# A change to a kernel

A Trainium2 kernel in raw Bass. Each change is traced through the code before it is run; then its result is given, and at the end why.

## The inputs

From the reference program:

~~~python
kernel_name = 'mk_recurrent_d1_jaxref_r4_cfdb0b'
_drawn_inputs = setup_inputs
def setup_inputs(seed: int=0):
    np.random.seed(seed)
    _w = jnp.asarray
    def _L0_attn_setup():
        import jax, jax.numpy as jnp
        import numpy as np
        B, T, D, H = (4, 512, 256, 16)
        HD = D // H
        def l2_norm(x, eps=1e-12):
            return x / jnp.maximum(jnp.linalg.norm(x, axis=-1, keepdims=True), eps)
        key = jax.random.key(seed)
        ks = jax.random.split(key, 11)
        std = 0.02
        w = lambda k, shape: jax.random.normal(k, shape, jnp.float32) * std
        return dict(x=jax.random.normal(ks[0], (B, T, D), jnp.float32), Wq=w(ks[1], (D, D)), Wk=w(ks[2], (D, D)), Wv=w(ks[3], (D, D)), Wgamma=w(ks[4], (D, H)), Wf1=w(ks[5], (D, HD)), Wf2=w(ks[6], (HD, D)), Wog1=w(ks[7], (D, HD)), Wog2=w(ks[8], (HD, D)), norm_w=jnp.ones((D,), jnp.float32), Wo=w(ks[9], (D, D)))
    _L0_attn_in = _L0_attn_setup()
    def _L0_ffn_setup():
        import jax, jax.numpy as jnp
        import numpy as np
        B, S, D = (2, 512, 256)
        E, K, DFF = (8, 2, 4 * 256)
        EPS_GATE = 1e-08
        EPS_LN = 1e-05
        key = jax.random.key(seed)
        ks = jax.random.split(key, 4)
        scaled = lambda k, shape, fan: jax.random.normal(k, shape, jnp.float32) / np.sqrt(fan).astype(np.float32)
        return {'x': jax.random.normal(ks[0], (B, S, D), jnp.float32), 'Wg': scaled(ks[1], (D, E), D), 'bg': jnp.zeros((E,), jnp.float32), 'W1': scaled(ks[2], (E, D, DFF), D), 'b1': jnp.zeros((E, DFF), jnp.float32), 'W2': scaled(ks[3], (E, DFF, D), DFF), 'b2': jnp.zeros((E, D), jnp.float32), 'gamma': jnp.ones((D,), jnp.float32), 'beta': jnp.zeros((D,), jnp.float32)}
    _L0_ffn_in = _L0_ffn_setup()
    _d = {'L0_attn_x': _L0_attn_in['x'], 'L0_attn_Wq': _L0_attn_in['Wq'], 'L0_attn_Wk': _L0_attn_in['Wk'], 'L0_attn_Wv': _L0_attn_in['Wv'], 'L0_attn_Wgamma': _L0_attn_in['Wgamma'], 'L0_attn_Wf1': _L0_attn_in['Wf1'], 'L0_attn_Wf2': _L0_attn_in['Wf2'], 'L0_attn_Wog1': _L0_attn_in['Wog1'], 'L0_attn_Wog2': _L0_attn_in['Wog2'], 'L0_attn_norm_w': _L0_attn_in['norm_w'], 'L0_attn_Wo': _L0_attn_in['Wo'], 'L0_ffn_Wg': _L0_ffn_in['Wg'], 'L0_ffn_bg': _L0_ffn_in['bg'], 'L0_ffn_W1': _L0_ffn_in['W1'], 'L0_ffn_b1': _L0_ffn_in['b1'], 'L0_ffn_W2': _L0_ffn_in['W2'], 'L0_ffn_b2': _L0_ffn_in['b2'], 'L0_ffn_gamma': _L0_ffn_in['gamma'], 'L0_ffn_beta': _L0_ffn_in['beta']}
    _x0 = _d['L0_attn_x']
    _d['L0_attn_x'] = jax.random.normal(jax.random.fold_in(jax.random.key(seed), 1), (8, 512, 256), dtype=_x0.dtype)
    del _x0
    return _d
def setup_inputs(seed=0):
    import zlib
    import numpy as np
    out = dict(_drawn_inputs(seed))
    spreads = {'L0_attn_norm_w': (1.0, 0.2),
     'L0_ffn_bg': (0.0, 0.1),
     'L0_ffn_b1': (0.0, 0.365),
     'L0_ffn_b2': (0.0, 0.1),
     'L0_ffn_gamma': (1.0, 0.2),
     'L0_ffn_beta': (0.0, 0.404)}
    factors = {'L0_attn_Wgamma': 8.0,
     'L0_attn_Wf1': 8.0,
     'L0_attn_Wf2': 8.0,
     'L0_attn_Wog1': 8.0,
     'L0_attn_Wog2': 8.0}
    for name, (base, spread) in spreads.items():
        noise = np.random.default_rng([zlib.crc32(name.encode()), seed]).standard_normal(out[name].shape)
        drawn = base * np.exp(spread * noise) if base else spread * noise
        out[name] = jnp.asarray(drawn.astype(out[name].dtype))
    for name, factor in factors.items():
        out[name] = (out[name] * factor).astype(out[name].dtype)
    return out
~~~

## The kernel

This version passes the check below. Parts that the changes do not touch are left out, as marked.

~~~python
from contextlib import ExitStack
import concourse.bass as bass
from concourse import mybir
F32 = mybir.dt.float32
ALU = mybir.AluOpType
ACT = mybir.ActivationFunctionType
AX = mybir.AxisListType
P = 128
B, T, D = 8, 512, 256
H, HD = 16, 16
E, DFF = 8, 1024
KC = D // P
FC = DFF // P
NT = B * T // P
NTB = T // P
REC = 5 * HD
A_, F_, K_, Q_, V_ = (HD * n for n in range(5))
MT = 256
MH = MT // P
NM = (2 * B * T - E) // MT + E
RING = 16
NP = RING // 2
NCH = T // RING
ROW = HD + 1
PREP = 8
CHAIN = 10
EPS = 1e-5
ZR = 3
ZP = NM * MT // NT // ZR
RS = 4
OB = 6
SL = 4
FR = 16
XW = D + 1
HEAD = 4
WOVEN = NCH - 4
LAG = 5
STATS = ((0, 4), (4, 8), (8, 16), (16, 24), (24, 32))
NORMS = tuple((q, q + 4) for q in range(0, NT - 4, 4)) + ((NT - 4, NT - 1), (NT - 1, NT))
GM = 8
def build(nc, x, wq, wk, wv, wgamma, wf1, wf2, wog1, wog2, norm_w, wo,
          wg, bg, w1, b1, w2, b2, gamma, beta, out):
    ctx = ExitStack()
    with ctx:
        def sb(name, shape):
            return ctx.enter_context(nc.sbuf_tensor(name, shape, F32))
        def ps(name, shape):
            return ctx.enter_context(nc.psum_tensor(name, shape, F32))
        def sem(name):
            return ctx.enter_context(nc.semaphore(name))
        rec_d = nc.dram_tensor("rec_d", [NCH, RING, B, H, REC], F32, kind="Internal").ap()
        xs_d = nc.dram_tensor("xs_d", [NM * MT, XW], F32, kind="Internal").ap()
        y_d = nc.dram_tensor("y_d", [NM * MT, D], F32, kind="Internal").ap()
        og_d = nc.dram_tensor("og_d", [NT, P, D], F32, kind="Internal").ap()
        o_d = nc.dram_tensor("o_d", [NCH, RING, B, D], F32, kind="Internal").ap()
        x_acc = sb("x_acc", [P, NT, XW])
        ident = sb("ident", [P, P])
        tri = sb("tri", [P, P])
        ones = sb("ones", [P, P])
        zero = sb("zero", [ZP, ZR * XW])
# ... lines 61 to 66 left out
        wts = sb("wts", [P, 2 * 2 * KC * DFF])
# ... lines 68 to 71 left out
        b1_sb = sb("b1_sb", [P, E * FC])
        b2_sb = sb("b2_sb", [1, E, D])
        bg_bc = sb("bg_bc", [P, E])
        gam_bc = sb("gam_bc", [P, D])
        bet_bc = sb("bet_bc", [P, D])
        stats = sb("stats", [P, NT, 6])
        nmean = sb("nmean", [P, NT])
        var = sb("var", [P, NT])
        rstd = sb("rstd", [P, NT])
        shift = sb("shift", [P, NT])
        lt = sb("lt", [P, 3, GM])
        neghalf = sb("neghalf", [P, NT])
        logits = sb("logits", [P, NT, E])
        gw = sb("gw", [P, 5, NT, E])
# ... lines 86 to 102 left out
        xg = [work[:, o2 + n * MH * XW:o2 + (n + 1) * MH * XW].rearrange("p (s d) -> p s d", s=MH) for n in range(2)]
        o3 = o2 + 2 * MH * XW
        ysb = [work[:, o3 + n * MH * D:o3 + (n + 1) * MH * D].rearrange("p (s d) -> p s d", s=MH) for n in range(2)]
# ... lines 106 to 114 left out
        etab = ctx.enter_context(nc.sbuf_tensor("etab", [P, NM], mybir.dt.int32))
        slot = sb("slot", [P, NT, 2])
        idx = ctx.enter_context(nc.sbuf_tensor("idx", [P, 2 * NT], mybir.dt.uint32))
        ysum = sb("ysum", [P, NT])
        ynm = sb("ynm", [P, NT])
        ysq = sb("ysq", [P, NT])
        yrs = sb("yrs", [P, NT])
        ysh = sb("ysh", [P, NT])
        junk = sb("junk", [P, 2, D])
        szg = sb("szg", [P, SL, D])
        rbh = sb("rbh", [P, 2, RING, REC])
        state = sb("state", [P, 2, HD, HD])
        decayed = sb("decayed", [P, HD, HD])
# ... lines 128 to 134 left out
        psA = [ps(f"psA{n}", [P, 512]) for n in range(2)]
        psB = [ps(f"psB{n}", [P, 512]) for n in range(2)]
        psF = [ps(f"psF{n}", [P, 512]) for n in range(2)]
        psT = [ps(f"psT{n}", [P, 512]) for n in range(2)]
# ... lines 139 to 147 left out
        s_c = sem("s_c")
        s_pool0 = sem("s_pool0")
# ... lines 150 to 186 left out
        s_zero = sem("s_zero")
        s_gate1 = sem("s_gate1")
        s_idx = sem("s_idx")
# ... lines 190 to 194 left out
        s_xg = [sem(f"s_xg{n}") for n in range(2)]
        s_xgT = sem("s_xgT")
        s_xgs = sem("s_xgs")
        s_yd = [sem(f"s_yd{n}") for n in range(2)]
        s_h = sem("s_h")
        s_hb = sem("s_hb")
        s_y = sem("s_y")
        s_ys = sem("s_ys")
        s_first = [sem(f"s_first{n}") for n in range(2)]
        s_both = [sem(f"s_both{n}") for n in range(2)]
        s_sum = sem("s_sum")
        s_ynm = sem("s_ynm")
        s_sq = sem("s_sq")
        s_yp = sem("s_yp")
        s_yr = sem("s_yr")
        s_yn = sem("s_yn")
        s_zm = sem("s_zm")
        s_z = sem("s_z")
        s_sz = sem("s_sz")
        s_g2 = sem("s_g2")
        s_rb = [sem(f"s_rb{n}") for n in range(2)]
        s_prep = sem("s_prep")
# ... lines 217 to 241 left out
        o_r = o_d.rearrange("n t b d -> n b t d")
        xs_z = xs_d.rearrange("(n p r) d -> n p (r d)", p=ZP, r=ZR)
        xs_v = xs_d.rearrange("(t s p) d -> t p s d", s=MH, p=P)
        y_v = y_d.rearrange("(t s p) d -> t p s d", s=MH, p=P)
        w1_v = w1.rearrange("e (c p) n -> e p c n", p=P)
        w2_v = w2.rearrange("e (m p) n -> e p m n", p=P)
        N_W, N_C = 10, 7
        block = ctx.enter_context(nc.Block())
        def per_tile(eng, step, s=2):
            for n in range(s):
                step(n, n, True, False)
            with eng.Fori(1, NT // s - 1) as turn:
                for u in range(s):
                    step(turn * s + u, u, False, False)
            for n in range(NT - s, NT):
                step(n, n % s, False, True)
        @block.sync
        def _(sp):
            def load_x(g):
                for n in range(*STATS[g]):
                    sp.dma_start(x_acc[:, n, 0:D], x_v[n]).then_inc(s_x[g], 16)
            load_x(0)
            for n, w in enumerate((wf1, wog1)):
# ... lines 265 to 267 left out
            for w, lo, hi in ((wv, 0, D), (wgamma, D, D + H), (wg, D + H, D + H + E)):
                sp.dma_start(w_vgg[:, :, lo:hi], w.rearrange("(c p) n -> p c n", p=P)).then_inc(s_w, 16)
            sp.wait_ge(s_pool0, 1)
            for n, w in enumerate((wf2, wog2)):
                sp.dma_start(w_up[n * HD:(n + 1) * HD, n * D:(n + 1) * D], w).then_inc(s_w, 16)
            sp.dma_start(bg_bc[:, :], bg.partition_broadcast(P)).then_inc(s_w, 16)
            for g in range(1, len(STATS)):
                load_x(g)
            sp.dma_start(wo_sb[:, :, :], wo.rearrange("(c p) n -> p c n", p=P)).then_inc(s_c, 16)
            for c in range(KC):
                sp.dma_start(nw[:, c:c + 1], norm_w.rearrange("(p a) -> p a", a=1)[c * P:(c + 1) * P]).then_inc(s_c, 16)
            sp.dma_start(b1_rows[:, :], b1.rearrange("e (m p) -> (e m) p", p=P)).then_inc(s_c, 16)
            sp.dma_start(b2_sb[:, :, :], b2.rearrange("(a e) n -> a e n", a=1)).then_inc(s_c, 16)
            sp.dma_start(gam_bc[:, :], gamma.partition_broadcast(P)).then_inc(s_c, 16)
            sp.dma_start(bet_bc[:, :], beta.partition_broadcast(P)).then_inc(s_c, 16)
            sp.wait_ge(s_pool0, 2)
            def spill(n):
                u4 = n % RS
                sp.wait_ge(s_og, n + 1)
                sp.dma_start(og_d[n], ogs[:, u4, :]).then_inc(s_ogd[u4], 16)
                sp.wait_ge(s_rec, n + 1)
                sp.wait_ge(s_f, n + 1)
                sp.wait_ge(s_v, n + 1)
                sp.dma_start(rec_w[n], rec[:, u4, :, :].rearrange("p h c -> p (h c)")).then_inc(s_recd[u4], 16)
            def load_chunk(c, u):
                sp.dma_start(rbh[:, u, :, :], rec_r[c]).then_inc(s_rb[u], 16)
            def store_chunk(c):
                sp.dma_start(o_w[c], obh[:, c % OB, :, :]).then_inc(s_od[c % OB], 16)
            def next_chunk(c):
                sp.wait_ge(s_o, (c + 1) * NP)
                sp.wait_ge(s_recd[(c + 2) % RS], 16 * ((c + 2) // RS + 1))
                load_chunk(c + 2, c % 2)
            for n in range(NT):
                spill(n)
                if n < 2:
                    sp.wait_ge(s_recd[n % RS], 16)
                    load_chunk(n, n)
                sp.dma_start(xs_z[n], zero[:, :]).then_inc(s_zero, 16)
                done, at = divmod(n - HEAD + 1, NP)
                if at == 0 and done > 0:
                    next_chunk(done - 1)
# ... lines 309 to 311 left out
                next_chunk(c)
                store_chunk(c)
            for u in range(2):
                sp.wait_ge(s_yd[u], 16 * ((NM + 1 - u) // 2))
            for u in range(RS):
                sp.wait_ge(s_ogd[u], 16 * (NT // RS))
            def fetch(n):
                sp.wait_ge(s_od[n % OB], 16 * (n // OB + 1))
                if n >= FR:
                    sp.wait_ge(s_oT, n - FR + 1)
                if n >= SL:
                    sp.wait_ge(s_mul, n - SL + 1)
                sp.dma_start(f_on[:, n % FR, :], o_r[n]).then_inc(s_fl[n % SL], 16)
                sp.dma_start(fog[:, n % SL, :], og_d[n]).then_inc(s_fl[n % SL], 16)
            def fetch_x(n):
                if n >= SL:
                    sp.wait_ge(s_out[n % SL], 16 * (n // SL))
                sp.dma_start(fx[:, n % SL, :], x_v[n]).then_inc(s_xl[n % SL], 16)
            def store(n):
                sp.wait_ge(s_res, n + 1)
                sp.dma_start(out_v[n], fx[:, n % SL, :]).then_inc(s_out[n % SL], 16)
            for n in range(2):
                fetch(n)
# ... lines 335 to 354 left out
            for u in range(SL):
                sp.wait_ge(s_out[u], 16 * (NT // SL))
        @block.gpsimd
        def _(pool):
            pool.memset(w_up[:, :], 0.0).then_inc(s_pool0, 1)
            pool.memset(zero[:, :], 0.0).then_inc(s_pool0, 1)
            pool.memset(ident[:, :], 0.0).then_inc(s_id, 1)
            pool.memset(tri[:, :], 1.0).then_inc(s_id, 1)
            pool.memset(ones[:, :], 1.0).then_inc(s_id, 1)
            pool.memset(neghalf[:, :], -0.5).then_inc(s_id, 1)
            for row, first, step in ((down8, E, -1), (thr, 0, MT), (tidx, 0, 1)):
                pool.iota(row[:, :], [[step, row.shape[1]]], base=first, channel_multiplier=0,
                          allow_small_or_imprecise_dtypes=True).then_inc(s_id, 1)
            pool.wait_ge(s_id, 7)
            pool.affine_select(out=ident[:, :], in_=ident[:, :], compare_op=ALU.not_equal, fill=1.0,
                               base=0, pattern=[[-1, P]], channel_multiplier=1).then_inc(s_id, 1)
            pool.affine_select(out=tri[:, :], in_=tri[:, :], compare_op=ALU.is_gt, fill=0.0,
                               base=0, pattern=[[1, P]], channel_multiplier=-1).then_inc(s_id, 1)
            def scales(g):
                lo, hi = STATS[g]
                pool.wait_ge(s_var, g + 1)
                pool.tensor_tensor(rstd[:, lo:hi], var[:, lo:hi], neghalf[:, lo:hi], ALU.pow).then_inc(s_pr, 1)
                pool.wait_ge(s_pr, g + 1)
                pool.tensor_tensor(shift[:, lo:hi], nmean[:, lo:hi], rstd[:, lo:hi], ALU.mult).then_inc(s_rstd, hi - lo)
            def factors(n, u, first, last):
                pool.wait_ge(s_f2, n + 1)
                pool.wait_ge(s_gam, n + 1)
                pool.tensor_tensor(f2[:, u, :].rearrange("p (h c) -> p h c", h=H), f2[:, u, :].rearrange("p (h c) -> p h c", h=H),
                                   gam[:, u, :].unsqueeze(2).broadcast_to([P, H, HD]), ALU.mult).then_inc(s_fg, 1)
                pool.wait_ge(s_ss, n + 1)
                pool.tensor_scalar(ssm[:, u, :], ss[:, u, :], 1e-24, None, ALU.max).then_inc(s_ssm, 1)
                pool.wait_ge(s_ssm, n + 1)
                if not first:
                    pool.wait_ge(s_kn, n - 1)
                pool.tensor_tensor(rinv[:, u, :], ssm[:, u, :], neghalf[:, 0:H], ALU.pow).then_inc(s_ng, 1)
# ... lines 390 to 393 left out
                scales(n + 2)
            for n in range(3, NT):
                factors(n, n % 2, False, False)
            pool.wait_ge(s_zero, 16 * NT)
            pool.wait_ge(s_slot, 2)
            pool.wait_ge(s_xn, NT)
            pool.wait_ge(s_gate1, 1)
            pool.tensor_copy(idx[:, :], slot[:, :, :].rearrange("p t c -> p (t c)")).then_inc(s_idx, 1)
            pool.wait_ge(s_idx, 1)
            def scatter(n, c):
                pool.indirect_dma_start(xs_d, bass.IndirectOffsetOnAxis(idx[:, 2 * n + c:2 * n + c + 1], 0),
                                        x_acc[:, n, :], None).then_inc(s_sc, 16)
            for n in range(NT):
                scatter(n, 0)
            pool.wait_ge(s_sc, 16 * NT)
            pool.tensor_copy(x_acc[:, :, D], gs[:, 4, :]).then_inc(s_idx, 1)
            pool.wait_ge(s_idx, 2)
            for n in range(NT):
                scatter(n, 1)
            pool.wait_ge(s_sc, 32 * NT)
            for u in range(2):
                pool.wait_ge(s_yd[u], 16 * ((NM + 1 - u) // 2))
            def gather_first(g):
                for n in range(g * GM, (g + 1) * GM):
                    pool.indirect_dma_start(x_acc[:, n, 0:D], None, y_d,
                                            bass.IndirectOffsetOnAxis(idx[:, 2 * n:2 * n + 1], 0)).then_inc(s_first[g % 2], 16)
            def gather_second(g):
                pool.wait_ge(s_first[g % 2], 16 * GM * (g // 2 + 1))
                for n in range(g * GM, (g + 1) * GM):
                    pool.indirect_dma_start(x_acc[:, n, 0:D], None, y_d,
                                            bass.IndirectOffsetOnAxis(idx[:, 2 * n + 1:2 * n + 2], 0),
                                            compute_op=ALU.add).then_inc(s_both[g % 2], 16)
            def spreads(g):
                lo, hi = g * GM, (g + 1) * GM
                pool.wait_ge(s_sq, hi)
                pool.tensor_scalar(ysq[:, lo:hi], ysq[:, lo:hi], 1.0 / D, EPS, ALU.mult, ALU.add).then_inc(s_yp, 1)
                pool.wait_ge(s_yp, 2 * g + 1)
                pool.tensor_tensor(yrs[:, lo:hi], ysq[:, lo:hi], neghalf[:, lo:hi], ALU.pow).then_inc(s_yp, 1)
                pool.wait_ge(s_yp, 2 * g + 2)
                pool.wait_ge(s_ynm, g + 1)
                pool.tensor_tensor(ysh[:, lo:hi], ynm[:, lo:hi], yrs[:, lo:hi], ALU.mult).then_inc(s_yr, 1)
            def affine(n):
                pool.wait_ge(s_yn, n + 1)
                pool.tensor_tensor(x_acc[:, n, 0:D], x_acc[:, n, 0:D], gam_bc[:, :], ALU.mult).then_inc(s_zm, 1)
                pool.wait_ge(s_zm, n + 1)
                pool.tensor_tensor(x_acc[:, n, 0:D], x_acc[:, n, 0:D], bet_bc[:, :], ALU.add).then_inc(s_z, 1)
            def gate(n):
                pool.wait_ge(s_sz, n + 1)
                pool.tensor_tensor(x_acc[:, n, 0:D], x_acc[:, n, 0:D], szg[:, n % SL, :], ALU.mult).then_inc(s_g2, 1)
            pool.wait_ge(s_c, 16 * N_C)
            gather_first(0)
            gather_first(1)
            gather_second(0)
            spreads(0)
            for g in range(NT // GM):
                if g + 1 < NT // GM:
                    gather_second(g + 1)
                if g + 2 < NT // GM:
                    gather_first(g + 2)
                for n in range(g * GM, (g + 1) * GM):
                    affine(n)
                    if n % GM >= 2:
                        gate(n - 2)
                if g + 1 < NT // GM:
                    spreads(g + 1)
                for n in range((g + 1) * GM - 2, (g + 1) * GM):
                    gate(n)
            def out_scales(q):
                lo, hi = NORMS[q]
                pool.wait_ge(s_fv, q + 1)
                pool.tensor_tensor(rstd[:, lo:hi], var[:, lo:hi], neghalf[:, lo:hi], ALU.pow).then_inc(s_fp, 1)
                pool.wait_ge(s_fp, q + 1)
                pool.tensor_tensor(shift[:, lo:hi], nmean[:, lo:hi], rstd[:, lo:hi], ALU.mult).then_inc(s_fr, hi - lo)
            def sum_up(n):
                pool.wait_ge(s_xl[n % SL], 16 * (n // SL + 1))
                pool.wait_ge(s_sgm, n + 1)
                pool.tensor_tensor(fx[:, n % SL, :], fx[:, n % SL, :], f_sg[:, n % SL, :], ALU.add).then_inc(s_res, 1)
            for s in range((NCH - WOVEN) * NP):
                for q, (lo, hi) in enumerate(NORMS):
# ... lines 473 to 481 left out
        def _(act):
            def normal(n):
                act.wait_ge(s_rstd, n + 1)
                act.activation(x_acc[:, n, 0:D], x_acc[:, n, 0:D], ACT.Identity, bias=shift[:, bass.ds(n, 1)],
                               scale=rstd[:, bass.ds(n, 1)]).then_inc(s_xn, 1)
            def turned(n, u, first):
                act.wait_ge(s_T, n + 1)
                if not first:
                    act.wait_ge(s_L, n - 1)
                    act.wait_ge(s_Bp, n - 1)
                act.activation(xTs[u][:, :, :], psT[u][:, 0:D].rearrange("p (c t) -> p c t", c=KC), ACT.Copy)\
                    .then_inc(s_xTs, 1)
            def heads(row):
                return row.rearrange("p (h c) -> p h c", h=H)
# ... lines 496 to 545 left out
            def expert_of(t):
                return act.value_load(etab[0:1, bass.ds(t, 1)], min_val=0, max_val=E - 1)
            def load_w1(e, v):
                act.dma_start(w1_sb[v][:, :, :], w1_v[e]).then_inc(s_w1d[v], 16)
            def load_w2(e, v):
                act.dma_start(w2_sb[v][:, :, :], w2_v[e]).then_inc(s_w2d[v], 16)
            def load_rows(t, v):
                act.dma_start(xg[v][:, :, :], xs_v[t]).then_inc(s_xg[v], 16)
            def turn_rows(t, v):
                act.wait_ge(s_xgT, t + 1)
                act.activation(xgT[:, :, :], psT[v][:, :].rearrange("p (c t) -> p c t", c=KC), ACT.Copy).then_inc(s_xgs, 1)
            def expert_tile(t, v, first, last):
                e = act.value_load(etab[0:1, bass.ds(t, 1)], min_val=0, max_val=E - 1)
                for m in range(FC):
                    act.wait_ge(s_h, t * FC + (m + 1))
                    act.activation(hT[:, m, :], ph[m % 4][:, 0:MT], ACT.Gelu,
                                   bias=b1_sb[:, bass.ds(e * FC + m, 1)]).then_inc(s_hb, 1)
                if last == 0:
                    later = expert_of(t + 2)
                    load_w1(later, v)
                if last < 2:
                    turn_rows(t + 1, 1 - v)
                for q in range(MH):
                    act.wait_ge(s_y, t * MH + (q + 1))
                    if not first:
                        act.wait_ge(s_yd[v], (t // 2) * 16)
                    act.activation(ysb[v][:, q, :], psF[q][:, 0:D], ACT.Copy, scale=xg[v][:, q, D:D + 1]).then_inc(s_ys, 1)
                if last == 0:
                    load_w2(later, v)
                act.wait_ge(s_ys, t * MH + (MH + 2))
                if last == 0:
                    load_rows(t + 2, v)
                act.dma_start(y_v[t], ysb[v][:, :, :]).then_inc(s_yd[v], 16)
            for t in range(2):
                e = expert_of(t)
                load_w1(e, t)
# ... lines 582 to 590 left out
                    expert_tile(tp * 2 + v, v, False, 0)
            for t in range(NM - 3, NM):
                expert_tile(t, t % 2, False, max(0, t - (NM - 3)))
            def moments(g):
                lo, hi = g * GM, (g + 1) * GM
                act.wait_ge(s_both[g % 2], 16 * GM * (g // 2 + 1))
                for n in range(lo, hi):
                    if n >= 2:
                        act.wait_ge(s_sum, n - 1)
                    if g > 0:
                        act.wait_ge(s_sq, lo)
                    act.activation(junk[:, n % 2, :], x_acc[:, n, 0:D], ACT.Copy, accum_out=ysum[:, n:n + 1]).then_inc(s_sum, 1)
                act.wait_ge(s_sum, hi)
                act.activation(ynm[:, lo:hi], ysum[:, lo:hi], ACT.Copy, scale=-1.0 / D).then_inc(s_ynm, 1)
                act.wait_ge(s_ynm, g + 1)
                for n in range(lo, hi):
                    if n >= 2:
                        act.wait_ge(s_sq, n - 1)
                    act.activation(junk[:, n % 2, :], x_acc[:, n, 0:D], ACT.Square, bias=ynm[:, n:n + 1],
                                   accum_out=ysq[:, n:n + 1]).then_inc(s_sq, 1)
            moments(0)
            for g in range(NT // GM):
                act.wait_ge(s_yr, g + 1)
                for n in range(g * GM, (g + 1) * GM):
                    act.activation(x_acc[:, n, 0:D], x_acc[:, n, 0:D], ACT.Identity, bias=ysh[:, n:n + 1],
                                   scale=yrs[:, n:n + 1]).then_inc(s_yn, 1)
                if g + 1 < NT // GM:
                    moments(g + 1)
                for n in range(g * GM, (g + 1) * GM):
                    act.wait_ge(s_z, n + 1)
                    if n >= SL:
                        act.wait_ge(s_g2, n - SL + 1)
                    act.activation(szg[:, n % SL, :], x_acc[:, n, 0:D], ACT.Sigmoid).then_inc(s_sz, 1)
            for n in range(NT):
                act.wait_ge(s_fr, n + 1)
                act.activation(f_on[:, n % FR, :], f_on[:, n % FR, :], ACT.Identity, bias=shift[:, n:n + 1],
                               scale=rstd[:, n:n + 1]).then_inc(s_on, 1)
                act.wait_ge(s_oT, n + 1)
                if n >= 2:
# ... lines 630 to 633 left out
        def _(pe):
            def turn(n, u, first):
                pe.wait_ge(s_xn, n + 1)
                if not first:
                    pe.wait_ge(s_t1, n - 1)
                for c in range(KC):
                    mm = pe.transpose(psT[u][:, c * P:(c + 1) * P], x_acc[:, n, c * P:(c + 1) * P], ident[:, :])
                mm.then_inc(s_T, 1)
# ... lines 642 to 679 left out
            def turn_rows(t, v, nth):
                pe.wait_ge(s_xg[v], nth * 16 + 16)
                for c in range(KC):
                    for q in range(MH):
                        mm = pe.transpose(psT[v][:, c * MT + q * P:c * MT + (q + 1) * P],
                                          xg[v][:, q, c * P:(c + 1) * P], ident[:, :])
                mm.then_inc(s_xgT, 1)
            def expert_tile(t, v, nth, last):
                pe.wait_ge(s_w1d[v], nth * 16 + 16)
                pe.wait_ge(s_w2d[v], nth * 16 + 16)
                pe.wait_ge(s_xgs, t + 1)
                for m in range(FC):
                    pe.wait_ge(s_hb, t * FC + (m + 1))
                    for c in range(KC):
                        mm = pe.matmul(ph[m % 4][:, 0:MT], w1_sb[v][:, c, m * P:(m + 1) * P], xgT[:, c, :],
                                       start=(c == 0), stop=(c == KC - 1))
                    mm.then_inc(s_h, 1)
                if not last:
                    turn_rows(t + 1, 1 - v, nth + v)
                e = pe.value_load(etab[0:1, bass.ds(t, 1)], min_val=0, max_val=E - 1)
                for q in range(MH):
                    pe.wait_ge(s_ys, t * MH + (q + 1))
                    for m in range(FC):
                        if q == 0:
                            pe.wait_ge(s_hb, t * FC + (m + 5))
                        pe.matmul(psF[q][:, 0:D], hT[:, m, q * P:(q + 1) * P], w2_sb[v][:, m, :],
                                  start=(m == 0), stop=False)
                    pe.matmul(psF[q][:, 0:D], ones[0:1, :], b2_flat[:, bass.ds(e * D, D)], start=False, stop=True)\
                        .then_inc(s_y, 1)
            turn_rows(0, 0, 0)
            with pe.Fori(0, (NM - 1) // 2) as tp:
                for v in range(2):
                    expert_tile(tp * 2 + v, v, tp, False)
            expert_tile(NM - 1, 0, (NM - 1) // 2, True)
            for n in range(NT):
                v = n % 2
                pe.wait_ge(s_on, n + 1)
                if n >= 2:
                    pe.wait_ge(s_oTs, n - 1)
                for c in range(KC):
                    mm = pe.transpose(psT[v][:, c * P:(c + 1) * P], f_on[:, n % FR, c * P:(c + 1) * P], ident[:, :])
                mm.then_inc(s_oT, 1)
                pe.wait_ge(s_oTs, n + 1)
                if n >= 2:
                    pe.wait_ge(s_sgm, n - 1)
                for c in range(KC):
                    mm = pe.matmul(psA[v][:, 0:D], oTs[v][:, c, :], wo_sb[:, c, :], start=(c == 0), stop=(c == KC - 1))
                mm.then_inc(s_s, 1)
        @block.vector
        def _(dve):
# ... lines 730 to 744 left out
            def in_stats(g):
                lo, hi = STATS[g]
                dve.wait_ge(s_x[g], 16 * (hi - lo))
                for n in range(lo, hi):
                    dve.bn_stats(stats[:, n, :], x_acc[:, n, 0:D]).then_inc(s_st, 1)
                dve.wait_ge(s_st, hi)
                spread(lo, hi, s_stc, 6 * g)
                dve.tensor_scalar(var[:, lo:hi], lt[:, 2, 0:hi - lo], 1.0 / D, EPS, ALU.mult, ALU.add).then_inc(s_var, 1)
            def heads(row):
                return row.rearrange("p (h c) -> p h c", h=H)
            def sides(row):
                return row.rearrange("p (s h c) -> p h s c", s=2, h=H)
            def silu(n):
                u, u4 = n % 2, n % RS
                dve.wait_ge(s_sg, n + 1)
                if n >= RS:
                    dve.wait_ge(s_recd[u4], (n // RS) * 16)
                dve.tensor_tensor(rec[:, u4, :, K_:K_ + 2 * HD].rearrange("p h (s c) -> p h s c", s=2), sides(psA[u][:, :]),
                                  sides(sg[:, u, :]), ALU.mult).then_inc(s_kq, 1)
            def square_sums(n):
                u = n % 2
                dve.wait_ge(s_v, n + 1)
                dve.tensor_tensor(logits[:, n, :], psB[u][:, D + H:D + H + E], bg_bc[:, :], ALU.add).then_inc(s_lg, 1)
                dve.wait_ge(s_ksq, n + 1)
                if n >= 2:
                    dve.wait_ge(s_ssm, n - 1)
                dve.tensor_reduce(ss[:, u, :], heads(ksq), AX.X, ALU.add).then_inc(s_ss, 1)
            def scale_k(n):
                u, u4 = n % 2, n % RS
                dve.wait_ge(s_ng, n + 1)
                dve.tensor_tensor(rec[:, u4, :, K_:K_ + HD], rec[:, u4, :, K_:K_ + HD],
                                  rinv[:, u, :].unsqueeze(2).broadcast_to([P, H, HD]), ALU.mult).then_inc(s_kn, 1)
            def scale_a(n):
                u, u4 = n % 2, n % RS
                dve.wait_ge(s_kn, n + 1)
                dve.wait_ge(s_fg, n + 1)
                dve.scalar_tensor_tensor(out=rec[:, u4, :, A_:A_ + HD], in0=rec[:, u4, :, K_:K_ + HD], scalar=-1.0,
                                         in1=heads(f2[:, u, :]), op0=ALU.mult, op1=ALU.mult).then_inc(s_rec, 1)
            def route():
                wide = [P, NT, E]
                def over_e(v):
                    return gs[:, v, :].unsqueeze(2).broadcast_to(wide)
                rank = down8[:, :].unsqueeze(1).broadcast_to(wide)
                done = [0]
                def link(ins):
                    ins.then_inc(s_dG, 1)
                    done[0] += 1
                    dve.wait_ge(s_dG, done[0])
# ... lines 793 to 801 left out
                def largest(values, top, at, mask):
                    link(dve.tensor_reduce(gs[:, top, :], values, AX.X, ALU.max))
                    link(dve.tensor_tensor(mask, values, over_e(top), ALU.is_equal))
                    link(dve.tensor_tensor(mask, mask, rank, ALU.mult))
                    link(dve.tensor_reduce(gs[:, at, :], mask, AX.X, ALU.max))
                    link(dve.tensor_tensor(mask, rank, over_e(at), ALU.is_equal))
# ... lines 808 to 839 left out
            def gate_o(n):
                dve.wait_ge(s_fl[n % SL], 32 * (n // SL + 1))
                dve.tensor_tensor(f_on[:, n % FR, :], f_on[:, n % FR, :], fog[:, n % SL, :], ALU.mult).then_inc(s_mul, 1)
            def out_stats(n):
                dve.wait_ge(s_mul, n + 1)
                dve.bn_stats(stats[:, n, :], f_on[:, n % FR, :]).then_inc(s_fb, 1)
            def out_spread(q):
                lo, hi = NORMS[q]
                dve.wait_ge(s_fb, hi)
                spread(lo, hi, s_fs, 6 * q)
                dve.tensor_scalar(var[:, lo:hi], lt[:, 2, 0:hi - lo], 1.0 / D, EPS, ALU.mult, ALU.add).then_inc(s_fv, 1)
            def gated(n):
                dve.wait_ge(s_s, n + 1)
                dve.wait_ge(s_g2, n + 1)
                if n >= SL:
                    dve.wait_ge(s_res, n - SL + 1)
                dve.tensor_tensor(f_sg[:, n % SL, :], psA[n % 2][:, 0:D], x_acc[:, n, 0:D], ALU.mult).then_inc(s_sgm, 1)
# ... lines 857 to 872 left out
            def over_k(row):
                return row.unsqueeze(2).broadcast_to([P, HD, HD])
            def over_v(row):
                return row.unsqueeze(1).broadcast_to([P, HD, HD])
            def read_second(g, n, par, u):
                dve.tensor_tensor(prod_q[:, 1 - par, 1, :, 0:HD], state[:, par, :, :], over_v(rbh[:, u, 2 * n + 1, Q_:Q_ + HD]),
                                  ALU.mult).then_inc(s_q2, 1)
            def output(g, n, par, v):
                dve.wait_ge(s_q2, g)
                dve.tensor_reduce(obh[:, v, 2 * n:2 * n + 2, :], prod_q[:, 1 - par, :, :, :], AX.X, ALU.add).then_inc(s_o, 1)
# ... lines 883 to 930 left out
            def chunk(c, u, slots=None, outs=None):
                dve.wait_ge(s_rb[u], c // 2 * 16 + 16)
                prepare(c, u)
                for n in range(NP):
                    before = (n - 1, u) if n else (NP - 1, 1 - u)
                    if slots is not None and slots + n == NT + 1:
                        route()
                    two_steps(c * NP + n, n, u, before if c or n else None,
                              (s_od[c % OB], c // OB * 16) if n == 1 and c >= OB else None,
                              slots + n if slots is not None and slots + n <= NT else None,
                              outs + n if outs is not None else None)
# ... lines 942 to 967 left out
_INS = ['L0_attn_x', 'L0_attn_Wq', 'L0_attn_Wk', 'L0_attn_Wv', 'L0_attn_Wgamma', 'L0_attn_Wf1', 'L0_attn_Wf2',
        'L0_attn_Wog1', 'L0_attn_Wog2', 'L0_attn_norm_w', 'L0_attn_Wo', 'L0_ffn_Wg', 'L0_ffn_bg', 'L0_ffn_W1',
        'L0_ffn_b1', 'L0_ffn_W2', 'L0_ffn_b2', 'L0_ffn_gamma', 'L0_ffn_beta']
_OUTS = [((B, T, D), 'float32')]
def kernel(**inputs):
# ... lines 973 to 978 left out
    for name in _INS:
        a = _np.ascontiguousarray(inputs[name])
        arrays[f"in_{name}_dram"] = a
        args.append(nc.dram_tensor(f"in_{name}_dram", a.shape, _mybir.dt.from_np(a.dtype), kind="ExternalInput").ap())
    for i, (shape, dtype) in enumerate(_OUTS):
        dt = _mybir.dt.from_np(_np.dtype(dtype))
        args.append(nc.dram_tensor(f"out_{i}_dram", shape, dt, kind="ExternalOutput").ap())
# ... lines 986 to 990 left out
~~~

## The check

Each version is built for the chip and then run in the instruction-level simulator with its race detector on. The run must end, and the outputs must be finite and agree with the reference within bounds. A version can fail by a data race, a semaphore race, a deadlock, NaN or inf, wrong values, a read of memory that it has not written, or a refusal by the build. The simulator fills memory that was never written with NaN and refuses most reads of bytes that still belong to an earlier tile.

## Change 1, to the kernel above

~~~diff
--- before.py
+++ after.py
@@ -26,18 +26,20 @@
 CHAIN = 10
 EPS = 1e-5
 ZR = 3
-ZP = NM * MT // NT // ZR
+ZP = P
+ZN = NM * MT // (ZP * ZR)
 RS = 4
 OB = 6
 SL = 4
 FR = 16
-XW = D + 1
+XW = D + 2
 HEAD = 4
 WOVEN = NCH - 4
 LAG = 5
 STATS = ((0, 4), (4, 8), (8, 16), (16, 24), (24, 32))
 NORMS = tuple((q, q + 4) for q in range(0, NT - 4, 4)) + ((NT - 4, NT - 1), (NT - 1, NT))
-GM = 8
+GM = 4
+YR = 3
 def build(nc, x, wq, wk, wv, wgamma, wf1, wf2, wog1, wog2, norm_w, wo,
           wg, bg, w1, b1, w2, b2, gamma, beta, out):
     ctx = ExitStack()
@@ -50,7 +52,7 @@
             return ctx.enter_context(nc.semaphore(name))
         rec_d = nc.dram_tensor("rec_d", [NCH, RING, B, H, REC], F32, kind="Internal").ap()
         xs_d = nc.dram_tensor("xs_d", [NM * MT, XW], F32, kind="Internal").ap()
-        y_d = nc.dram_tensor("y_d", [NM * MT, D], F32, kind="Internal").ap()
+        y_d = nc.dram_tensor("y_d", [2 * NT * P + ZP * ZR, D], F32, kind="Internal").ap()
         og_d = nc.dram_tensor("og_d", [NT, P, D], F32, kind="Internal").ap()
         o_d = nc.dram_tensor("o_d", [NCH, RING, B, D], F32, kind="Internal").ap()
         x_acc = sb("x_acc", [P, NT, XW])
@@ -72,14 +74,13 @@
         b1_sb = sb("b1_sb", [P, E * FC])
         b2_sb = sb("b2_sb", [1, E, D])
         bg_bc = sb("bg_bc", [P, E])
-        gam_bc = sb("gam_bc", [P, D])
-        bet_bc = sb("bet_bc", [P, D])
+        gb = sb("gb", [P, 2, KC])
         stats = sb("stats", [P, NT, 6])
         nmean = sb("nmean", [P, NT])
         var = sb("var", [P, NT])
         rstd = sb("rstd", [P, NT])
         shift = sb("shift", [P, NT])
-        lt = sb("lt", [P, 3, GM])
+        lt = sb("lt", [P, 3, 8])
         neghalf = sb("neghalf", [P, NT])
         logits = sb("logits", [P, NT, E])
         gw = sb("gw", [P, 5, NT, E])
@@ -115,13 +116,17 @@
         etab = ctx.enter_context(nc.sbuf_tensor("etab", [P, NM], mybir.dt.int32))
         slot = sb("slot", [P, NT, 2])
         idx = ctx.enter_context(nc.sbuf_tensor("idx", [P, 2 * NT], mybir.dt.uint32))
+        ids = ctx.enter_context(nc.sbuf_tensor("ids", [P, 2, MH], mybir.dt.uint32))
         ysum = sb("ysum", [P, NT])
         ynm = sb("ynm", [P, NT])
         ysq = sb("ysq", [P, NT])
         yrs = sb("yrs", [P, NT])
         ysh = sb("ysh", [P, NT])
         junk = sb("junk", [P, 2, D])
-        szg = sb("szg", [P, SL, D])
+        gT = sb("gT", [P, 2, KC, P])
+        o4 = YR * 2 * GM * D
+        yab = wts[:, 0:o4].rearrange("p (r c g d) -> p r c g d", r=YR, c=2, g=GM)
+        yn = wts[:, o4:o4 + 2 * GM * D].rearrange("p (u d) -> p u d", u=2 * GM)
         rbh = sb("rbh", [P, 2, RING, REC])
         state = sb("state", [P, 2, HD, HD])
         decayed = sb("decayed", [P, HD, HD])
@@ -200,17 +205,18 @@
         s_hb = sem("s_hb")
         s_y = sem("s_y")
         s_ys = sem("s_ys")
-        s_first = [sem(f"s_first{n}") for n in range(2)]
-        s_both = [sem(f"s_both{n}") for n in range(2)]
         s_sum = sem("s_sum")
         s_ynm = sem("s_ynm")
         s_sq = sem("s_sq")
         s_yp = sem("s_yp")
         s_yr = sem("s_yr")
         s_yn = sem("s_yn")
-        s_zm = sem("s_zm")
-        s_z = sem("s_z")
-        s_sz = sem("s_sz")
+        s_ids = sem("s_ids")
+        s_yl = [sem(f"s_yl{n}") for n in range(YR)]
+        s_yab = sem("s_yab")
+        s_yT = sem("s_yT")
+        s_gT = sem("s_gT")
+        s_gB = sem("s_gB")
         s_g2 = sem("s_g2")
         s_rb = [sem(f"s_rb{n}") for n in range(2)]
         s_prep = sem("s_prep")
@@ -242,10 +248,10 @@
         o_r = o_d.rearrange("n t b d -> n b t d")
         xs_z = xs_d.rearrange("(n p r) d -> n p (r d)", p=ZP, r=ZR)
         xs_v = xs_d.rearrange("(t s p) d -> t p s d", s=MH, p=P)
-        y_v = y_d.rearrange("(t s p) d -> t p s d", s=MH, p=P)
+        y_v = y_d[0:2 * NT * P, :].rearrange("(c g n p) d -> c g p n d", c=2, n=GM, p=P)
         w1_v = w1.rearrange("e (c p) n -> e p c n", p=P)
         w2_v = w2.rearrange("e (m p) n -> e p m n", p=P)
-        N_W, N_C = 10, 7
+        N_W, N_C = 10, 9
         block = ctx.enter_context(nc.Block())
         def per_tile(eng, step, s=2):
             for n in range(s):
@@ -278,9 +284,10 @@
                 sp.dma_start(nw[:, c:c + 1], norm_w.rearrange("(p a) -> p a", a=1)[c * P:(c + 1) * P]).then_inc(s_c, 16)
             sp.dma_start(b1_rows[:, :], b1.rearrange("e (m p) -> (e m) p", p=P)).then_inc(s_c, 16)
             sp.dma_start(b2_sb[:, :, :], b2.rearrange("(a e) n -> a e n", a=1)).then_inc(s_c, 16)
-            sp.dma_start(gam_bc[:, :], gamma.partition_broadcast(P)).then_inc(s_c, 16)
-            sp.dma_start(bet_bc[:, :], beta.partition_broadcast(P)).then_inc(s_c, 16)
-            sp.wait_ge(s_pool0, 2)
+            for v, vec in enumerate((gamma, beta)):
+                for c in range(KC):
+                    sp.dma_start(gb[:, v, c:c + 1], vec.rearrange("(p a) -> p a", a=1)[c * P:(c + 1) * P]).then_inc(s_c, 16)
+            sp.wait_ge(s_pool0, 4)
             def spill(n):
                 u4 = n % RS
                 sp.wait_ge(s_og, n + 1)
@@ -302,7 +309,8 @@
                 if n < 2:
                     sp.wait_ge(s_recd[n % RS], 16)
                     load_chunk(n, n)
-                sp.dma_start(xs_z[n], zero[:, :]).then_inc(s_zero, 16)
+                if n < ZN:
+                    sp.dma_start(xs_z[n], zero[:, :]).then_inc(s_zero, 16)
                 done, at = divmod(n - HEAD + 1, NP)
                 if at == 0 and done > 0:
                     next_chunk(done - 1)
@@ -312,7 +320,7 @@
                 next_chunk(c)
                 store_chunk(c)
             for u in range(2):
-                sp.wait_ge(s_yd[u], 16 * ((NM + 1 - u) // 2))
+                sp.wait_ge(s_yd[u], 16 * MH * ((NM + 1 - u) // 2))
             for u in range(RS):
                 sp.wait_ge(s_ogd[u], 16 * (NT // RS))
             def fetch(n):
@@ -358,6 +366,11 @@
         def _(pool):
             pool.memset(w_up[:, :], 0.0).then_inc(s_pool0, 1)
             pool.memset(zero[:, :], 0.0).then_inc(s_pool0, 1)
+            pool.iota(x_acc[:, :, D + 1], [[P, NT]], base=0, channel_multiplier=1,
+                      allow_small_or_imprecise_dtypes=True).then_inc(s_pool0, 1)
+            pool.wait_ge(s_pool0, 3)
+            pool.iota(zero[:, :].rearrange("p (r d) -> p r d", r=ZR)[:, :, D + 1], [[1, ZR]], base=2 * NT * P,
+                      channel_multiplier=ZR, allow_small_or_imprecise_dtypes=True).then_inc(s_pool0, 1)
             pool.memset(ident[:, :], 0.0).then_inc(s_id, 1)
             pool.memset(tri[:, :], 1.0).then_inc(s_id, 1)
             pool.memset(ones[:, :], 1.0).then_inc(s_id, 1)
@@ -394,7 +407,7 @@
                 scales(n + 2)
             for n in range(3, NT):
                 factors(n, n % 2, False, False)
-            pool.wait_ge(s_zero, 16 * NT)
+            pool.wait_ge(s_zero, 16 * ZN)
             pool.wait_ge(s_slot, 2)
             pool.wait_ge(s_xn, NT)
             pool.wait_ge(s_gate1, 1)
@@ -407,22 +420,26 @@
                 scatter(n, 0)
             pool.wait_ge(s_sc, 16 * NT)
             pool.tensor_copy(x_acc[:, :, D], gs[:, 4, :]).then_inc(s_idx, 1)
-            pool.wait_ge(s_idx, 2)
+            pool.tensor_scalar(x_acc[:, :, D + 1], x_acc[:, :, D + 1], float(NT * P), None, ALU.add).then_inc(s_idx, 1)
+            pool.wait_ge(s_idx, 3)
             for n in range(NT):
                 scatter(n, 1)
             pool.wait_ge(s_sc, 32 * NT)
-            for u in range(2):
-                pool.wait_ge(s_yd[u], 16 * ((NM + 1 - u) // 2))
-            def gather_first(g):
-                for n in range(g * GM, (g + 1) * GM):
-                    pool.indirect_dma_start(x_acc[:, n, 0:D], None, y_d,
-                                            bass.IndirectOffsetOnAxis(idx[:, 2 * n:2 * n + 1], 0)).then_inc(s_first[g % 2], 16)
-            def gather_second(g):
-                pool.wait_ge(s_first[g % 2], 16 * GM * (g // 2 + 1))
-                for n in range(g * GM, (g + 1) * GM):
-                    pool.indirect_dma_start(x_acc[:, n, 0:D], None, y_d,
-                                            bass.IndirectOffsetOnAxis(idx[:, 2 * n + 1:2 * n + 2], 0),
-                                            compute_op=ALU.add).then_inc(s_both[g % 2], 16)
+            def land(t):
+                v = t % 2
+                pool.wait_ge(s_xg[v], 16 * (t // 2 + 1))
+                if t >= 1:
+                    pool.wait_ge(s_yd[1 - v], 16 * MH * ((t + 1) // 2))
+                if t >= 2:
+                    pool.wait_ge(s_yd[v], 16 * MH * (t // 2))
+                pool.tensor_copy(ids[:, v, :], xg[v][:, :, D + 1]).then_inc(s_ids, 1)
+                pool.wait_ge(s_ids, t + 1)
+                for q in range(MH):
+                    pool.wait_ge(s_ys, t * MH + (q + 3))
+                    pool.indirect_dma_start(y_d, bass.IndirectOffsetOnAxis(ids[:, v, q:q + 1], 0),
+                                            ysb[v][:, q, :], None).then_inc(s_yd[v], 16)
+            for t in range(NM):
+                land(t)
             def spreads(g):
                 lo, hi = g * GM, (g + 1) * GM
                 pool.wait_ge(s_sq, hi)
@@ -432,32 +449,8 @@
                 pool.wait_ge(s_yp, 2 * g + 2)
                 pool.wait_ge(s_ynm, g + 1)
                 pool.tensor_tensor(ysh[:, lo:hi], ynm[:, lo:hi], yrs[:, lo:hi], ALU.mult).then_inc(s_yr, 1)
-            def affine(n):
-                pool.wait_ge(s_yn, n + 1)
-                pool.tensor_tensor(x_acc[:, n, 0:D], x_acc[:, n, 0:D], gam_bc[:, :], ALU.mult).then_inc(s_zm, 1)
-                pool.wait_ge(s_zm, n + 1)
-                pool.tensor_tensor(x_acc[:, n, 0:D], x_acc[:, n, 0:D], bet_bc[:, :], ALU.add).then_inc(s_z, 1)
-            def gate(n):
-                pool.wait_ge(s_sz, n + 1)
-                pool.tensor_tensor(x_acc[:, n, 0:D], x_acc[:, n, 0:D], szg[:, n % SL, :], ALU.mult).then_inc(s_g2, 1)
-            pool.wait_ge(s_c, 16 * N_C)
-            gather_first(0)
-            gather_first(1)
-            gather_second(0)
-            spreads(0)
             for g in range(NT // GM):
-                if g + 1 < NT // GM:
-                    gather_second(g + 1)
-                if g + 2 < NT // GM:
-                    gather_first(g + 2)
-                for n in range(g * GM, (g + 1) * GM):
-                    affine(n)
-                    if n % GM >= 2:
-                        gate(n - 2)
-                if g + 1 < NT // GM:
-                    spreads(g + 1)
-                for n in range((g + 1) * GM - 2, (g + 1) * GM):
-                    gate(n)
+                spreads(g)
             def out_scales(q):
                 lo, hi = NORMS[q]
                 pool.wait_ge(s_fv, q + 1)
@@ -568,14 +561,14 @@
                 for q in range(MH):
                     act.wait_ge(s_y, t * MH + (q + 1))
                     if not first:
-                        act.wait_ge(s_yd[v], (t // 2) * 16)
+                        act.wait_ge(s_yd[v], (t // 2) * (16 * MH))
                     act.activation(ysb[v][:, q, :], psF[q][:, 0:D], ACT.Copy, scale=xg[v][:, q, D:D + 1]).then_inc(s_ys, 1)
                 if last == 0:
                     load_w2(later, v)
-                act.wait_ge(s_ys, t * MH + (MH + 2))
                 if last == 0:
+                    act.wait_ge(s_ys, t * MH + (MH + 2))
+                    act.wait_ge(s_ids, t + 1)
                     load_rows(t + 2, v)
-                act.dma_start(y_v[t], ysb[v][:, :, :]).then_inc(s_yd[v], 16)
             for t in range(2):
                 e = expert_of(t)
                 load_w1(e, t)
@@ -591,36 +584,59 @@
                     expert_tile(tp * 2 + v, v, False, 0)
             for t in range(NM - 3, NM):
                 expert_tile(t, t % 2, False, max(0, t - (NM - 3)))
+            for u in range(2):
+                act.wait_ge(s_yd[u], 16 * MH * ((NM + 1 - u) // 2))
+            def load_y(g):
+                for c in range(2):
+                    act.dma_start(yab[:, g % YR, c, :, :], y_v[c, g]).then_inc(s_yl[g % YR], 16)
+            def summed(n):
+                bank = (psB, psF)[n // GM % 2][n % GM // 2]
+                return bank[:, n % 2 * D:(n % 2 + 1) * D]
             def moments(g):
                 lo, hi = g * GM, (g + 1) * GM
-                act.wait_ge(s_both[g % 2], 16 * GM * (g // 2 + 1))
                 for n in range(lo, hi):
+                    act.wait_ge(s_yab, hi)
                     if n >= 2:
                         act.wait_ge(s_sum, n - 1)
                     if g > 0:
                         act.wait_ge(s_sq, lo)
-                    act.activation(junk[:, n % 2, :], x_acc[:, n, 0:D], ACT.Copy, accum_out=ysum[:, n:n + 1]).then_inc(s_sum, 1)
+                    act.activation(junk[:, n % 2, :], summed(n), ACT.Copy, accum_out=ysum[:, n:n + 1]).then_inc(s_sum, 1)
                 act.wait_ge(s_sum, hi)
                 act.activation(ynm[:, lo:hi], ysum[:, lo:hi], ACT.Copy, scale=-1.0 / D).then_inc(s_ynm, 1)
                 act.wait_ge(s_ynm, g + 1)
                 for n in range(lo, hi):
                     if n >= 2:
                         act.wait_ge(s_sq, n - 1)
-                    act.activation(junk[:, n % 2, :], x_acc[:, n, 0:D], ACT.Square, bias=ynm[:, n:n + 1],
+                    act.activation(junk[:, n % 2, :], summed(n), ACT.Square, bias=ynm[:, n:n + 1],
                                    accum_out=ysq[:, n:n + 1]).then_inc(s_sq, 1)
+            def turned_back(n):
+                act.wait_ge(s_gB, n + 1)
+                act.activation(x_acc[:, n, 0:D], psA[n % 2][:, 0:D], ACT.Copy).then_inc(s_g2, 1)
+            for g in range(YR):
+                load_y(g)
             moments(0)
             for g in range(NT // GM):
                 act.wait_ge(s_yr, g + 1)
                 for n in range(g * GM, (g + 1) * GM):
-                    act.activation(x_acc[:, n, 0:D], x_acc[:, n, 0:D], ACT.Identity, bias=ysh[:, n:n + 1],
+                    if n >= 2 * GM:
+                        act.wait_ge(s_yT, n - 2 * GM + 1)
+                    act.activation(yn[:, n % (2 * GM), :], summed(n), ACT.Identity, bias=ysh[:, n:n + 1],
                                    scale=yrs[:, n:n + 1]).then_inc(s_yn, 1)
+                if g + YR < NT // GM:
+                    act.wait_ge(s_yab, (g + 1) * GM)
+                    load_y(g + YR)
                 if g + 1 < NT // GM:
                     moments(g + 1)
                 for n in range(g * GM, (g + 1) * GM):
-                    act.wait_ge(s_z, n + 1)
-                    if n >= SL:
-                        act.wait_ge(s_g2, n - SL + 1)
-                    act.activation(szg[:, n % SL, :], x_acc[:, n, 0:D], ACT.Sigmoid).then_inc(s_sz, 1)
+                    act.wait_ge(s_yT, n + 1)
+                    if n >= 2:
+                        act.wait_ge(s_gB, n - 1)
+                    for c in range(KC):
+                        act.activation(gT[:, n % 2, c, :], psT[n % 2][:, c * P:(c + 1) * P], ACT.Silu,
+                                       bias=gb[:, 1, c:c + 1], scale=gb[:, 0, c:c + 1]).then_inc(s_gT, 1)
+                    if n > 0:
+                        turned_back(n - 1)
+            turned_back(NT - 1)
             for n in range(NT):
                 act.wait_ge(s_fr, n + 1)
                 act.activation(f_on[:, n % FR, :], f_on[:, n % FR, :], ACT.Identity, bias=shift[:, n:n + 1],
@@ -711,6 +727,38 @@
                 for v in range(2):
                     expert_tile(tp * 2 + v, v, tp, False)
             expert_tile(NM - 1, 0, (NM - 1) // 2, True)
+            def add_experts(g):
+                pe.wait_ge(s_yl[g % YR], 32 * (g // YR + 1))
+                if g >= 2:
+                    pe.wait_ge(s_yn, (g - 1) * GM)
+                for n in range(g * GM, (g + 1) * GM):
+                    bank = (psB, psF)[g % 2][n % GM // 2]
+                    for c in range(2):
+                        mm = pe.matmul(bank[:, n % 2 * D:(n % 2 + 1) * D], ident[:, :], yab[:, g % YR, c, n % GM, :],
+                                       start=(c == 0), stop=(c == 1))
+                    mm.then_inc(s_yab, 1)
+            def turn_back(n):
+                pe.wait_ge(s_gT, KC * (n + 1))
+                if n >= 2:
+                    pe.wait_ge(s_g2, n - 1)
+                for c in range(KC):
+                    mm = pe.transpose(psA[n % 2][:, c * P:(c + 1) * P], gT[:, n % 2, c, :], ident[:, :])
+                mm.then_inc(s_gB, 1)
+            add_experts(0)
+            for g in range(NT // GM):
+                if g + 1 < NT // GM:
+                    add_experts(g + 1)
+                for n in range(g * GM, (g + 1) * GM):
+                    pe.wait_ge(s_yn, n + 1)
+                    if n >= 2:
+                        pe.wait_ge(s_gT, KC * (n - 1))
+                    for c in range(KC):
+                        mm = pe.transpose(psT[n % 2][:, c * P:(c + 1) * P], yn[:, n % (2 * GM), c * P:(c + 1) * P], ident[:, :])
+                    mm.then_inc(s_yT, 1)
+                    if n > 0:
+                        turn_back(n - 1)
+            turn_back(NT - 1)
+            pe.wait_ge(s_g2, NT)
             for n in range(NT):
                 v = n % 2
                 pe.wait_ge(s_on, n + 1)
~~~

### Trace

**Step 1. The diff in order.**
- Constants: `ZP = P`, `ZN`, `XW = D + 2`, `GM = 4`, `YR = 3`.
- `y_d` gets `2 * NT * P + ZP * ZR` rows.
- `gam_bc`/`bet_bc` become `gb`. `lt` is fixed at 8. `ids` and `gT` are new, and `szg` goes.
- `yab` and `yn` are views of `wts`.
- Semaphores: `s_first`, `s_both`, `s_zm`, `s_z`, `s_sz` go. `s_ids`, `s_yl`, `s_yab`, `s_yT`, `s_gT`, `s_gB` come.
- `y_v` is regrouped and `N_C` becomes 9.
- SP: gamma/beta columns, `s_pool0` to 4, `ZN` zero stores, `s_yd` scaled by `MH`.
- Pool: two iotas, the second id add, `land`, bare `spreads`.
- ACT: no y store; `s_ids` wait, `load_y`, moments from PSUM, Silu, `turned_back`.
- PE: `add_experts`, transposes into `psT`, `turn_back` into `psA`.

**Step 2. Sizes.** NM = 8184//256 + 8 = 39, so `xs_d` has 9984 rows. ZN = 9984/384 = 26 exactly, so 26 stores cover every row. `y_d` has 8192 + 384 = 8576 rows. The old ZP was 104, which agrees with 9984/32/3. SBUF growth: `x_acc` 128 bytes, `zero` 12, `gb` 16, `ids` 16, `gT` 2048, two `xg` 32. Against that, 4096 (`szg`) and 2048 (the broadcasts) are freed. The sizing of `work` is left out.

**Step 3. Ids.** The first iota gives `x_acc[:, n, D + 1]` = 128n + p, disjoint from the `0:D` loads. The second waits `s_pool0` at 3, so the zero memset is complete, then writes 8192 + 3p + r, at most 8575. SP waits 4 before storing `zero`. Before the second scatter `s_sc` is 16·32, the add yields 4096 + 128n + p, and `s_idx` at 3 covers both edits. All values are exact in fp32.

**Step 4. Can two scatters hit one `y_d` row?** Real ids are unique. A padding row r has id 8192 + r mod 384, so 128-row blocks k and k+3 can collide. `land(1)` waits `s_yd[0]` ≥ 32. `land(2)` waits `s_yd[1]` ≥ 32·(3//2) = 32 and `s_yd[0]` ≥ 32. `land(38)` waits `s_yd[1]` ≥ 32·19 and `s_yd[0]` ≥ 32·19. Only blocks 2t and 2t+1 fly together, and these differ. Indices within one DMA are also unique, which the Trainium skill's DMA page requires.

**Step 5. Tile hand-off.** The printed wait `t * MH + (MH + 2)` implies `s_ys` starts from 2. Copy q of tile t makes it 2t+q+3, exactly what `land` waits. ACT overwrites `ysb[v]` only at `s_yd[v]` ≥ 32·(t//2), with both row stores of t−2 landed. `ids[:, v, :]` is rewritten under the same count. `load_rows(t + 2, v)` now waits both `s_ys` and `s_ids` ≥ t+1, so neither the scale read nor the id read is overtaken. Does this cycle? `land(t)` needs rows t, scatters t−1 and ACT's copies of t; ACT needs the id copy only after those copies. No circle appears. At t=37 and 38 no load follows, so dropping the `s_ys` wait there leaves no overwrite exposed.

**Step 6. Who frees `wts` for `yab`?** o4 = 3·2·4·256 = 6144, plus 2048 is 8192, and `wts` holds 2·2·2·1024 = 8192 elements. ACT waits `s_yd` at 640 and 608 (20 and 19 tiles, 32 each). Those imply the last `s_ys` and `s_y`, hence all weight matmuls. That wait also orders the `y_d` writes before the loads. Row c·4096 + g·512 + n·128 + p in `y_v` matches the ids. The definitions of `f_on`, `fog`, `fx`, `f_sg` are left out, so overlap with `wts` cannot be tested.

**Step 7. `yab` ring.** Two loads give 32 per use. PE waits 32·(g//3+1). `load_y(3)` waits `s_yab` ≥ 4, so group 0 has been read; the last, `load_y(7)` at g=4, waits 20 and reuses slot 1 after group 4. Partial completions cannot meet the full count early, because the next use is issued after PE consumed the previous one.

**Step 8. PSUM accumulation and banks.** Even groups use `psB[0..1]`, odd ones `psF[0..1]`, two 256-column halves each. Could the second half's `start` spoil the first? It clears the bank's bits but not its data, by the Trainium skill's PSUM page, and the first pair has already finished accumulating. `moments(g)` waits `s_yab` ≥ hi for the entire group, so ACT does not read a bank still being filled. `add_experts(2)` waits `s_yn` ≥ 4, and `add_experts(7)` waits 24; the normalisation is the last reader of `summed`. Prior expert reads of these banks precede `s_yl`.

**Step 9. PE and ACT by hand.** PE: sums 0 and 1, turns n=0, then n=1, then `turn_back(0)` on `s_gT` ≥ 2. ACT: moments 0, yn 0..3, `load_y(3)` and moments 1 (`s_yab` ≥ 8, already issued by PE), Silu 0, Silu 1, `turned_back(0)` on `s_gB` ≥ 1. At n=2 PE needs `s_gT` ≥ 2, and ACT needs `s_yT` ≥ 3 and `s_gB` ≥ 1. At n=3 `turn_back(2)` needs `s_gT` ≥ 6 and `s_g2` ≥ 1. At the group edge PE's `add_experts(2)` needs `s_yn` ≥ 4, and ACT's `turned_back(2)` needs `turn_back(2)`, already issued. At n=4 PE needs `s_gT` ≥ 6 and then 8 for `turn_back(3)`, both from group 0. At the end, `turn_back(31)` needs 64 and `turned_back(31)` needs `s_gB` at 32. It drains.

**Step 10. Slot reuse.** `yn` has 8 slots: n=8 waits `s_yT` ≥ 1. `psT[n % 2]` waits both Silu pieces of n−2. `gT` waits `s_gB` ≥ n−1. `psA` waits `s_g2` ≥ n−1, and before the output projection PE waits `s_g2` ≥ 32. `junk` keeps its `s_sum`/`s_sq` waits. DVE's `gated` reads `x_acc` only after `s_g2` ≥ n+1, and the scatters that read `x_acc` ended before `land`.

**Step 11. Removed waits and `gb`.** Pool's `s_c` wait leaves with `gam_bc`. Loads on `s_c` are 1+2+1+1+4 = 9, equal to `N_C`. Who waits before ACT reads `gb`? The consuming waits for `wo_sb`, `b1_rows` and `b2_sb` are left out. PE must have `b2_sb` before `s_y`, and ACT follows `s_y`, so a full-count wait there would cover `gb`, though it is unseen.

**Step 12. Values and operands.** The transpose puts features on partitions, so `gb[:, 0, c]` and `gb[:, 1, c]` are gamma and beta per feature. Silu(gamma·y + beta) equals the former z·sigmoid(z). Silu is in the skill's function list. Pool touches no PSUM: `spreads` uses SBUF only. `bn_stats` groups reach 8, which `lt` holds.

**Step 13. Weighing.** No printed line leads to a fault. The riskiest new access is `yab` over the weight area, closed by ACT's `16 * MH * ((NM + 1 - u) // 2)` waits. Next is the dump-row reuse, closed by `land`'s two `s_yd` waits. What remains open is unseen: where `f_on` and its companions lie, and the `s_c` wait. The forecast is a pass.

Verdict before the run: it passes the check (chance of passing: 77 in 100).

### Result

The version passed the check. It also gave the right result on a Trainium2 chip.

## Why change 1 passed

A near version failed with a data race:

~~~text
RaceCondition: Single-core race (core 0)
WRITE(y_d) without proper synchronization with prior op WRITE(y_d) that updates s_yd1 to 592, but this WRITE only waited on s_yd1 >= 576. Both are SDMA packets (numbered per (queue, engine) ring, over the whole run, in the order their producers registered them): prior is packet #138 on SWDGE queue 0 (qPoolDynamic) engine 0; current is packet #141 on SWDGE queue 0 (qPoolDynamic) engine 0: same ring (engine 0), but no packet from #138 up to (not including) #141 carries DMB or WB, and a bit on the later packet itself orders nothing before it. Remedy: DMB or WB on the earlier packet (or one betwee [cut]
[cut]
~~~

From that version to this one:

~~~diff
--- before.py
+++ after.py
@@ -429,4 +429,6 @@
                 v = t % 2
                 pool.wait_ge(s_xg[v], 16 * (t // 2 + 1))
+                if t >= 1:
+                    pool.wait_ge(s_yd[1 - v], 16 * MH * ((t + 1) // 2))
                 if t >= 2:
                     pool.wait_ge(s_yd[v], 16 * MH * (t // 2))
@@ -594,5 +596,5 @@
                 lo, hi = g * GM, (g + 1) * GM
                 for n in range(lo, hi):
-                    act.wait_ge(s_yab, n + 1)
+                    act.wait_ge(s_yab, hi)
                     if n >= 2:
                         act.wait_ge(s_sum, n - 1)
@@ -610,5 +612,5 @@
             def turned_back(n):
                 act.wait_ge(s_gB, n + 1)
-                act.activation(x_acc[:, n, 0:D], psT[n % 2][:, D:2 * D], ACT.Copy).then_inc(s_g2, 1)
+                act.activation(x_acc[:, n, 0:D], psA[n % 2][:, 0:D], ACT.Copy).then_inc(s_g2, 1)
             for g in range(YR):
                 load_y(g)
@@ -741,5 +743,5 @@
                     pe.wait_ge(s_g2, n - 1)
                 for c in range(KC):
-                    mm = pe.transpose(psT[n % 2][:, D + c * P:D + (c + 1) * P], gT[:, n % 2, c, :], ident[:, :])
+                    mm = pe.transpose(psA[n % 2][:, c * P:(c + 1) * P], gT[:, n % 2, c, :], ident[:, :])
                 mm.then_inc(s_gB, 1)
             add_experts(0)
~~~

The place most easily broken is the dump area of `y_d`. `zero` carries ids `2 * NT * P` + 3p + r and `xs_z` repeats them every 384 rows, so padding rows in 128-row blocks k and k+3 name the same `y_d` rows.

In the near version `land(38)` waited only `s_yd0` ≥ 608. Of `s_yd1`, Pool had last waited 576, in `land(37)`. The first scatter of tile 37, block 74, raises `s_yd1` to 592. Block 77, the second scatter of tile 38, is three blocks later. The message's packets fit: 64 row scatters come first, so blocks 74 and 77 are #138 and #141.

The added `pool.wait_ge(s_yd[1 - v], 16 * MH * ((t + 1) // 2))` makes `land(38)` wait `s_yd1` ≥ 608. Only blocks 2t and 2t+1 then fly together, and their dump rows differ.

The deciding rule is in the message and in the Trainium skill's DMA page: sharing a ring does not order two DMAs that write the same rows, and a wait on the full completion count does. The dump rows are never read back, since `y_v` stops at `2 * NT * P`; harm to the output from the unordered pair is not run.

The trace in hindsight. The forecast was right. Step 4 decided it: blocks k and k+3 share ids, and `land(38)` waits 32·19 on both semaphores. That is the hazard the near run reports.

Step 2 is false where it says "two `xg` 32". `XW` grows by one element, over 2 buffers of `MH` = 2 rows at 4 bytes, which is 16 bytes.

Step 6 left the placement of `f_on`, `fog`, `fx` and `f_sg` open, and step 11 the `s_c` wait before `gb` is read; both rested on left-out lines. The pass shows that neither fails the check, and the SBUF total, also unseen, fits.

To carry over. When a change scatters rows by id and lets padding rows share dump rows, find the distance at which ids repeat, and check that each scatter waits the full completion count of every earlier scatter at that distance, the other buffer's semaphore included.
